# A change to a kernel

A Trainium2 kernel in raw Bass. Each change is traced through the code before it is run; then its result is given, and at the end why.

## The inputs

From the reference program:

~~~python
kernel_name = 'mk_lm_tower_d1_tok_ids768_r4_e2d473'
~~~

The reference program's inputs, by name, type and shape:

~~~text
x: int32 [16, 256]
L0_tok_emb: float32 [8000, 192]
L0_tok_Wq: float32 [192, 768]
L0_tok_bq: float32 [768]
L0_tok_Wk: float32 [192, 768]
L0_tok_bk: float32 [768]
L0_tok_Wv: float32 [192, 768]
L0_tok_bv: float32 [768]
L0_tok_Wo: float32 [768, 192]
L0_tok_bo: float32 [192]
L0_tok_W1: float32 [192, 768]
L0_tok_b1: float32 [768]
L0_tok_W2: float32 [768, 192]
L0_tok_b2: float32 [192]
L0_tok_ln1_w: float32 [256, 192]
L0_tok_ln1_b: float32 [256, 192]
L0_tok_ln2_w: float32 [256, 192]
L0_tok_ln2_b: float32 [256, 192]
L0_attn_Wq: float32 [192, 192]
L0_attn_bq: float32 [192]
L0_attn_Wk: float32 [192, 192]
L0_attn_bk: float32 [192]
L0_attn_Wv: float32 [192, 192]
L0_attn_bv: float32 [192]
L0_attn_Wpk: float32 [192, 192]
L0_attn_bpk: float32 [192]
L0_attn_Wpv: float32 [192, 192]
L0_attn_bpv: float32 [192]
L0_ffn_ln1_g: float32 [192]
L0_ffn_ln1_b: float32 [192]
L0_ffn_qkv_w: float32 [192, 576]
L0_ffn_qkv_b: float32 [576]
L0_ffn_proj_w: float32 [192, 192]
L0_ffn_proj_b: float32 [192]
L0_ffn_ln2_g: float32 [192]
L0_ffn_ln2_b: float32 [192]
L0_ffn_gate_w: float32 [192, 8]
L0_ffn_w1: float32 [8, 192, 768]
L0_ffn_b1: float32 [8, 768]
L0_ffn_w2: float32 [8, 768, 192]
L0_ffn_b2: float32 [8, 192]
~~~

## The kernel

This version passes the check below. Parts that the changes do not touch are left out, as marked.

~~~python
import concourse.bass as bass
from concourse import mybir
from contextlib import ExitStack
P = 128
B, S, D, H = 16, 256, 192, 768
V = 8000
C = 96
CK = (C, C + 1)
NT = S // P
HC = H // P
HEADS, HD = 12, 16
NJ = 3
NE = 8
CHUNK = 32
# ... lines 15 to 28 stand in the diff
            "S0b", "S0a", "m0", "E0b", "E0a", "S1b", "o0", "S1a", "m1", "E1b", "E1a", "S2b", "o1", "S2a", "m2", "E2b", "E2a",
            "o2", "proj", "x2T", "logit", "rank"]
ACT_STEPS = ["yT", "v1", "p1", "y1T", "gelu", "hT", "v2", "pv", "e2", "wT",
             "xT", "v3", "qk1", "P0b", "P0a", "P1b", "P1a", "P2b", "P2a", "x2T"]
POOL_STEPS = ["idx", "r1", "r2", "r3", "r4", "r5", "base"]
DVE_STEPS = ["y", "q1", "max1", "p1T", "rr", "R1", "bs1", "mv1", "sq1", "st1", "nv1", "ve1", "z1", "y1",
             "R2", "bs2", "mv2", "sq2", "st2", "nv2", "ve2", "z2", "y2",
             "bs3", "mv3", "ve3", "h", "ph", "q2", "prod", "sc", "t1", "nm", "mr1", "t2", "mr2", "sel", "w",
             "den", "rden", "real", "u", "hn", "bs4", "mv4", "ve4", "x3", "qk0", "qk2",
# ... lines 38 to 44 stand in the diff
        "proj", "x2", "x2T", "logit", "rank"]
TURNS = (["xT", "y", "qk", "yT", "S0b", "q1", "S0a", "s1", "m0", "E0", "p1T", "S1b", "a1", "o0", "stat1", "S1a", "y1", "y1T",
          "m1", "E1", "f", "S2b", "stat2", "o1", "y2", "h", "S2a", "h_ph", "m2", "E2", "q2", "o2", "s2", "topk1", "proj",
          "topk2", "x2", "w", "x2T", "logit", "sum", "rank", "x3"])
class At:
    def __init__(self, names):
        self.names, self.next = names, {s: 0 for s in SLOTS}
# ... lines 52 to 57 left out
def block_kernel(nc, A, out):
    f32, i32, u32 = mybir.dt.float32, mybir.dt.int32, mybir.dt.uint32
# ... lines 60 to 63 left out
    with ctx:
        def sb(name, shape, dt=f32):
            return ctx.enter_context(nc.sbuf_tensor(name, shape, dt))
        def two(name, shape, dt=f32):
            return [sb(f"{name}_{s}", shape, dt) for s in SLOTS]
        def sem(name):
            return ctx.enter_context(nc.semaphore(name))
        const = sb("const", [P, sum(CONSTS.values())])
        K, at = {}, 0
# ... lines 73 to 75 left out
        ident = K["ident"]
# ... lines 77 to 83 left out
        e_at = [[h_ * sum(e_sizes) + sum(e_sizes[:i]) for i in range(5)] for h_ in range(2)]
        e_w1, e_w2, e_b1, e_b2 = ([arena[:, e_at[h_][i]:e_at[h_][i + 1]] for h_ in range(2)] for i in range(4))
        bo_row, b2_row = sb("bo_row", [C + 1, D]), sb("b2_row", [C + 1, D])
        a_wq, a_wk, a_wpk = (sb(f"a_{x}", [C, 2, D + 1]) for x in ("wq", "wk", "wpk"))
        m_qk1, m_qk2, m_qpk = (sb(f"m_{x}", [C + 1, 2, D + 1]) for x in ("qk1", "qk2", "qpk"))
        m_vo, m_ff = sb("m_vo", [C + 1, 2, D]), sb("m_ff", [C + 1, 2, D])
        w_v2, w_pv = sb("w_v2", [C + 1, 2, D]), sb("w_pv", [C + 1, 2, D])
        w_qk = sb("w_qk", [C + 1, 2, 2 * NJ * P])
        w_v3 = sb("w_v3", [C + 1, 2, D])
        w_proj = sb("w_proj", [P, NJ, D])
        w_gate = sb("w_gate", [C, 2, NE])
        ln1w, ln1b, ln2w, ln2b = (sb(f"ln{x}", [P, NT * D]) for x in ("1w", "1b", "2w", "2b"))
        affine = sb("affine", [C, 2, 4])
# ... lines 97 to 109 stand in the diff
        keys = [early[s][:, 0:NJ * 4 * S].rearrange("p (j i n) -> p j i n", j=NJ, i=4) for s in SLOTS]
        pP, pT = ([early[s][:, (2 * k) * S:(2 * k + 2) * S].rearrange("p (t n) -> p t n", t=NT) for s in SLOTS] for k in range(2))
        pr, qT = ([early[s][0:C + 1, (2 * k) * S:(2 * k + 2) * S].rearrange("p (c n) -> p c n", c=2) for s in SLOTS]
                  for k in range(2, 4))
        sc, sr = ([early[s][:, 8 * S + k * 3 * P:8 * S + (k + 1) * 3 * P] for s in SLOTS] for k in range(2))
        g_f = [early[s][:, 8 * S + 6 * P:] for s in SLOTS]
        vv, pv = two("vv", [P, NT, D]), two("pv", [P, NT, D])
        queries = two("queries", [P, NJ, S])
        vx = two("vx", [P, NT, HEADS, 32])
        prob = two("prob", [P, NT, 4, S])
        mb = two("mb", [P, NT, P])
        sh = two("sh", [P, S])
        on = two("on", [P, NJ, S])
        sm = two("sm", [P, 96])
        top = two("top", [P, 2 * NT, 8])
        ix = two("ix", [P, NT, 8], u32)
        oh = two("oh", [P, 2, NT, NE])
        rk = two("rk", [P, 2, NT, NE])
        lg = two("lg", [P, NT, NE])
        cnt = two("cnt", [P, NT, NE])
# ... lines 130 to 146 stand in the diff
        consts_loaded = sem("consts_loaded")
        tower_loaded = sem("tower_loaded")
        fold_mm = sem("fold_products_in_psum")
        fold_cp = sem("fold_products_copied")
        pool_preset, dve_preset = sem("pool_preset"), sem("dve_preset")
        pe_done = [sem(f"pe_done_{s}") for s in SLOTS]
        act_done = [sem(f"act_done_{s}") for s in SLOTS]
        dve_done = [sem(f"dve_done_{s}") for s in SLOTS]
        pool_done = [sem(f"pool_done_{s}") for s in SLOTS]
        gathered = [sem(f"gathered_{s}") for s in SLOTS]
# ... lines 157 to 175 stand in the diff
                for par in range(2):
                    e = pair * 2 + par
                    count = eng.value_load(steps_of[0:1, bass.ds(e, 1)], min_val=1, max_val=B * S // STEP)
                    before = eng.value_load(steps_of[0:1, bass.ds(e + NE, 1)], min_val=0, max_val=MAX_STEPS - 1)
                    if first is not None:
                        first(par, e, before)
                    with eng.Fori(0, count) as t:
                        body(par, e, t, before + t)
        def total_steps(eng):
            return (eng.value_load(steps_of[0:1, NE - 1:NE], min_val=1, max_val=B * S // STEP)
                    + eng.value_load(steps_of[0:1, 2 * NE - 1:2 * NE], min_val=0, max_val=MAX_STEPS - 1))
        def staggered(eng, chain, now):
            running_chain, stage = {}, {}
            def half(late, early, n_late, n_early):
                if late is not None:
                    now[late] = n_late
                if early is not None:
                    now[early] = n_early
                    running_chain[early] = chain(early)
                    stage[early] = next(running_chain[early])
                for name in TURNS:
                    s = late if name in LATE else early
                    if s is not None and stage[s] == name:
                        stage[s] = next(running_chain[s], None)
            half(None, 0, None, 0)
            with eng.Fori(0, ROUNDS - 1) as n:
                half(0, 1, n, n)
# ... lines 203 to 208 stand in the diff
        rest = [(w_v2, "w_v2"), (w_pv, "w_pv"), (w_qk, "w_qk"), (w_v3, "w_v3"), (w_proj, "w_proj"), (w_gate, "w_gate"),
                (ln1w, "ln1w"), (ln1b, "ln1b"), (ln2w, "ln2w"), (ln2b, "ln2b"), (affine, "affine")]
        block = ctx.enter_context(nc.Block())
        @block.sync
        def _(sp):
            sp.dma_start(ids[:], A["ids"]).then_inc(consts_loaded, 16)
            sp.dma_start(const[:], A["const"]).then_inc(consts_loaded, 16)
            for dst, name in tower:
                if name in ("bo", "b2"):
                    sp.dma_start(dst[C:C + 1, :], A[name]).then_inc(tower_loaded, 16)
                else:
                    sp.dma_start(dst[:], A[name]).then_inc(tower_loaded, 16)
            for dst, name in rest:
                if name.startswith("w_") and name not in ("w_proj", "w_gate"):
                    sp.dma_start(dst[0:C, 0, :], A[name][0:C, :]).then_inc(loaded, 16)
                    sp.dma_start(dst[:, 1, :], A[name][C:2 * C + 1, :]).then_inc(loaded, 16)
# ... lines 225 to 253 stand in the diff
        def products(lhsT, rhs, n_chunks, width):
            for half in range(2):
                for k in range(n_chunks):
# ... lines 257 to 263 left out
        def _(pe):
            pe.wait_ge(tower_loaded, 16 * len(tower))
            for k, (lhsT, rhs, n_chunks, width, _, _) in enumerate(folds):
# ... lines 267 to 269 left out
            pe.wait_ge(fold_cp, len(folds))
            pe.wait_ge(loaded, n_loaded)
            pe.wait_ge(consts_loaded, 32)
# ... lines 273 to 279 stand in the diff
                                                   v[:, t, c * C:(c + 1) * C], ident)
                return last
            def project_T(s, w, act, bank):
# ... lines 283 to 288 left out
            def project(s, w, act, bank, rows=CK, width=D):
# ... lines 290 to 295 left out
            now = {}
            def dve(s, name):
                pe.wait_ge(dve_done[s], dve_at.after(now[s], name))
            def act(s, name):
                pe.wait_ge(act_done[s], act_at.after(now[s], name))
            def chain(s):
# ... lines 302 to 306 left out
                project_T(s, m_qk1, xT, 1).then_inc(pe_done[s], pe_at.step(s, "q1"))
                project(s, m_vo, xT, 2).then_inc(pe_done[s], pe_at.step(s, "v1"))
# ... lines 309 to 338 left out
                project(s, m_ff, xT, 3).then_inc(pe_done[s], pe_at.step(s, "f"))
# ... lines 340 to 354 left out
                project_T(s, m_qk2, xT, 2).then_inc(pe_done[s], pe_at.step(s, "q2"))
                project_T(s, m_qpk, xT, 3).then_inc(pe_done[s], pe_at.step(s, "q3"))
                project(s, w_v2, xT, 0).then_inc(pe_done[s], pe_at.step(s, "v2"))
# ... lines 358 to 382 left out
                last.then_inc(pe_done[s], pe_at.step(s, "sum"))
                yield "xT"
                dve(s, "x3")
                transposes(s, h, 0).then_inc(pe_done[s], pe_at.step(s, "xT"))
                yield "qk"
                act(s, "xT")
                project(s, w_v3, xT, 0).then_inc(pe_done[s], pe_at.step(s, "v3"))
# ... lines 390 to 449 left out
                dve(s, "x2")
                transposes(s, x2, 0).then_inc(pe_done[s], pe_at.step(s, "x2T"))
                yield "logit"
                act(s, "x2T")
                project(s, w_gate, xT, 2, rows=(C, C), width=NE).then_inc(pe_done[s], pe_at.step(s, "logit"))
# ... lines 455 to 457 left out
                nc.tensor.matmul(r[:, 0:NE], K["before"], cnt[s][:, 0, :], start=True, stop=True)
                nc.tensor.matmul(r[:, NE:2 * NE], K["before"], cnt[s][:, 1, :], start=True, stop=False)
                nc.tensor.matmul(r[:, NE:2 * NE], K["ones"], cnt[s][:, 0, :], start=False, stop=True)
                nc.tensor.matmul(r[:, 2 * NE:3 * NE], K["ones"], cnt[s][:, 0, :], start=True, stop=False)
# ... lines 462 to 474 stand in the diff
            def weights(par, e, g):
                pe.wait_ge(e_loaded, e * 64 + 64)
                pe.sem_inc(pe_passed, 1)
            def step(par, e, t, g):
                def up(k):
                    w = e_w1[par][0:C, :].rearrange("p (c n) -> p c n", c=2)
                    for c in range(2):
                        last = nc.tensor.matmul(ps[0][:, k % 4, 0:STEP], w[:, c, k * P:(k + 1) * P], eT[0:C, c, :],
                                                start=(c == 0), stop=(c == 1))
                    last.then_inc(h_psum, 1)
                def down(k):
                    pe.wait_ge(h_ready, g * HC + (k + 1))
                    w = e_w2[par].rearrange("p (c n) -> p c n", c=HC)
                    for t_ in range(NT):
# ... lines 489 to 495 stand in the diff
                    if k == 1:
                        pe.wait_ge(y_ready, g + 1)
                    down(k - 1)
                pe.wait_ge(x_loaded, g * 16 + 32)
                turn()
                down(HC - 1).then_inc(y_psum, 1)
            each_step(pe, step, weights)
        @block.scalar
        def _(act):
            act.wait_ge(loaded, n_loaded)
            now = {}
            def pe(s, name):
                act.wait_ge(pe_done[s], pe_at.after(now[s], name))
            def dve(s, name):
                act.wait_ge(dve_done[s], dve_at.after(now[s], name))
            def copy_T(s, name):
                pe(s, name)
                nc.scalar.copy(xT[s][0:C, :, :], ps[s][0:C, 0, :]).then_inc(act_done[s], act_at.step(s, name))
# ... lines 514 to 519 left out
            def chain(s):
# ... lines 521 to 549 left out
                nc.scalar.activation(small(s, 7), small(s, 5), ACT.Exp, bias=small(s, 1)).then_inc(
# ... lines 551 to 565 left out
                for j in range(NJ):
                    yield f"E{j}"
                    for t in (1, 0):
                        part = f"{j}{'ab'[t]}"
                        pe(s, "E" + part)
                        nc.scalar.activation(prob[s][:, t, :, :].rearrange("p i n -> p (i n)"),
                                             ps[s][:, 2 * t:2 * t + 2, :].rearrange("p i n -> p (i n)"), ACT.Exp,
                                             scale=HD ** -0.5).then_inc(act_done[s], act_at.step(s, "P" + part))
                yield "x2T"
                affine_T(s, "x2T", 2)
            staggered(act, chain, now)
            for s in SLOTS:
                dve(s, "dg")
            nc.scalar.activation(logit_gap[:], logit_gap[:], ACT.Exp).then_inc(gap_exp, 1)
            def weights(par, e, g):
                act.wait_ge(e_loaded, e * 64 + 64)
            def step(par, e, t, g):
                for k in range(HC):
                    act.wait_ge(h_psum, g * HC + (k + 1))
# ... lines 585 to 598 stand in the diff
                        out=emb[s][:, t, :], out_offset=None, in_=A["emb"],
                        in_offset=bass.IndirectOffsetOnAxis(ap=idx[s][:, t:t + 1].bitcast(u32), axis=0)).then_inc(gathered[s], 16)
            def load_expert(e, par):
                for dst, name in ((e_w1[par][0:C, :], "e_w1"), (e_w2[par], "e_w2"), (e_b1[par], "e_b1"), (e_b2[par], "e_b2")):
                    nc.gpsimd.dma_start(dst, A[name][bass.ds(e, 1), :, :].rearrange("e p n -> p (e n)")).then_inc(e_loaded, 16)
            pool.wait_ge(fold_cp, len(folds))
            for s in SLOTS:
                nc.gpsimd.tensor_copy(idx[s][:], ids[:, s * NT:(s + 1) * NT]).then_inc(pool_preset, 1)
# ... lines 607 to 612 stand in the diff
            def rsqrt(s, name, wait, at, width):
                dve(s, wait)
                nc.gpsimd.tensor_tensor(small(s, at + width, width), small(s, at, width), K["power"][:, 0:width],
                                        ALU.pow).then_inc(pool_done[s], pool_at.step(s, name))
            def chain(s):
                yield "y"
                dve(s, "y")
                nc.gpsimd.tensor_copy(idx[s][:], ids[:, bass.ds((now[s] + 1) * (2 * NT) + s * NT, NT)]).then_inc(
                    pool_done[s], pool_at.step(s, "idx"))
                pool.wait_ge(pool_done[s], pool_at.after(now[s], "idx"))
                pool.sem_inc(pool_passed, 1)
# ... lines 624 to 628 left out
                yield "y2"
                rsqrt(s, "r3", "ve3", 20, 2)
                yield "sum"
# ... lines 632 to 634 left out
                nc.gpsimd.tensor_tensor(base[:, bass.ds(now[s] * 2 + s, 1), :].rearrange("p b d -> p (b d)"), hn[s][:], x3[s][:],
                                        ALU.add).then_inc(pool_done[s], pool_at.step(s, "base"))
                yield "rank"
                dve(s, "slot")
                pool.sem_inc(pool_passed, 1)
                for k in range(2):
# ... lines 641 to 682 stand in the diff
                nc.vector.memset(xT[s][C:C + 1, :, :], 1.0)
                nc.vector.memset(phT[s][C:C + 1, :, :], 1.0)
                nc.vector.memset(small(s, 94), 0.0)
            dve.wait_ge(consts_loaded, 32)
            nc.vector.tensor_copy(running[:], K["region"]).then_inc(dve_preset, 1)
            for k, (_, _, _, width, dst, bias) in enumerate(folds):
                dve.wait_ge(fold_mm, k + 1)
                scale = float(D) ** -0.5 if k >= 3 else 1.0
                last = nc.vector.tensor_scalar(dst[:, :, 0:width], ps[0][0:C + 1, 0:2, 0:width], scale, None, ALU.mult)
                last.then_inc(fold_cp, 1)
                if bias is not None:
                    dve.wait_ge(fold_cp, k + 1)
                    nc.vector.tensor_tensor(dst[C:C + 1, 1, :], dst[C:C + 1, 1, :], bias[C:C + 1, :], ALU.add).then_inc(dve_preset, 1)
            dve.wait_ge(dve_preset, 3)
            dve.wait_ge(pool_preset, 1 + len(SLOTS))
            dve.wait_ge(loaded, n_loaded)
            now = {}
            def pe(s, name):
                dve.wait_ge(pe_done[s], pe_at.after(now[s], name))
            def act(s, name):
                dve.wait_ge(act_done[s], act_at.after(now[s], name))
            def pool(s, name):
                dve.wait_ge(pool_done[s], pool_at.after(now[s], name))
            def mark(ins, s, name):
                ins.then_inc(dve_done[s], dve_at.step(s, name))
            def link(ins, s, name):
                mark(ins, s, name)
                dve.wait_ge(dve_done[s], dve_at.after(now[s], name))
            def plain():
                dve.sem_inc(dve_passed, 1)
            def tile(x, s, t):
                return x[s][:, t * D:(t + 1) * D]
# ... lines 715 to 729 left out
            def norm2d_out(s, k, b, dst):
                pool(s, f"r{k}")
                dve.wait_ge(dve_done[s], dve_at.after(now[s], f"z{k}"))
                link(nc.vector.scalar_tensor_tensor(dst[s][:], z[s][:], small(s, 15), b[:], ALU.mult, ALU.add),
                     s, f"y{k}")
            def row_stats(s, k, src):
                for t in range(NT):
                    last = nc.vector.bn_stats(small(s, 32 + 6 * t, 6), tile(src, s, t))
                link(last, s, f"bs{k}")
                plain()
                for t in range(NT):
                    last = nc.vector.bn_aggr(small(s, 16 + 2 * t, 2), small(s, 32 + 6 * t, 6))
                link(last, s, f"mv{k}")
            def variances(s):
# ... lines 744 to 750 stand in the diff
                return (x[s][:, 0:P], x[s][:, P:3 * P])
            def chain(s):
                yield "y"
                dve.wait_ge(gathered[s], (now[s] + 1) * 32)
                mark(nc.vector.tensor_tensor(y[s][:], emb[s][:].rearrange("p t d -> p (t d)"), K["pos"], ALU.add), s, "y")
                yield "q1"
                pe(s, "q1")
                mark(nc.vector.tensor_copy(flat(qT[s]), ps[s][0:C + 1, 1, :]), s, "q1")
                yield "s1"
                pe(s, "s1")
                mark(nc.vector.tensor_reduce(small(s, 0, 2), ps[s][:, 3, :].rearrange("p (t n) -> p t n", t=NT),
# ... lines 762 to 798 left out
                dve.wait_ge(dve_done[s], dve_at.after(now[s], "ph"))
# ... lines 800 to 835 left out
                link(nc.vector.tensor_tensor(small(s, 54, 2), small(s, 54, 2), K["real"], ALU.mult), s, "real")
# ... lines 837 to 860 left out
                def maxima(j, t):
                    part = f"{j}{'ab'[t]}"
# ... lines 863 to 872 left out
                for j in range(NJ):
# ... lines 874 to 883 left out
                    mark(nc.vector.tensor_tensor(q, ps[s][:, 0, 0:S], q, ALU.add), s, f"qm{j}")
# ... lines 885 to 888 left out
                link(nc.vector.tensor_tensor(x3[s][:], ps[s][:, 1, 0:NT * D], x3[s][:], ALU.add), s, "xx")
                row_stats(s, 5, x3)
                mark(nc.vector.tensor_scalar(small(s, 20, 2), variances(s), LN_EPS, None, ALU.add), s, "ve5")
# ... lines 892 to 897 stand in the diff
                plain()
                for t in range(NT):
                    last = nc.vector.max(top[s][:, t, :], lg[s][:, t, :])
                link(last, s, "top")
                plain()
                for t in range(NT):
                    last = nc.vector.max_index(ix[s][:, t, :], top[s][:, t, :], lg[s][:, t, :])
# ... lines 905 to 910 stand in the diff
                link(last, s, "oh")
                mark(nc.vector.tensor_tensor(flat(cnt[s]), flat(oh[s][:, 0, :, :]), flat(oh[s][:, 1, :, :]), ALU.add), s, "cnt")
                mark(nc.vector.tensor_tensor(logit_gap[:, bass.ds(now[s] * 2 + s, 1), :].rearrange("p b t -> p (b t)"), top[s][:, 0:NT, 1], top[s][:, 0:NT, 0], ALU.subtract), s, "dg")
                yield "rank"
                pe(s, "rank")
                link(nc.vector.tensor_tensor(pos_e[s][:], ps[s][:, 3, 0:NT * NE].rearrange("p (t e) -> p t e", t=NT),
                                             running[:].unsqueeze(1).to_broadcast([P, NT, NE]), ALU.add), s, "pos")
                link(nc.vector.tensor_tensor(running[:], ps[s][:, 3, NT * NE:3 * NE], running[:], ALU.add), s, "run")
                link(nc.vector.tensor_tensor(rk[s][:], oh[s][:], pos_e[s][:].unsqueeze(1).to_broadcast([P, 2, NT, NE]),
                                             ALU.mult), s, "pick")
# ... lines 921 to 951 stand in the diff
                last.then_inc(xT_ready, 1)
            def weights(par, e, g):
# ... lines 954 to 1002 stand in the diff
def constants(np):
    p = np.arange(P)[:, None]
    f = np.float32
    c = {"ident": np.eye(P), "ones": np.ones((P, P)), "mean": np.full((P, P), 1.0 / P), "before": p < np.arange(P)[None, :]}
    pos = np.arange(S, dtype=f)[:, None]
    i = np.arange(D, dtype=f)[None, :]
    ang = pos / np.power(f(10000.0), i / f(D))
    enc = np.where(np.arange(D)[None, :] % 2 == 0, np.sin(ang), np.cos(ang)).astype(f)
    c["pos"] = enc.reshape(NT, P, D).transpose(1, 0, 2).reshape(P, NT * D)
    s = np.arange(2 * P)[None, :]
    c["mask"] = np.concatenate([np.where(s[:, :P] < p, 0.0, MASKED), np.where((s >= p) & (s < p + P), 0.0, MASKED)], 1)
    c["seq"] = np.concatenate([s[:, :P] == p - 1, s == p + P - 1], 1)
    ph = np.zeros((P, S))
    for t in range(1, S):
        first = (t - 1) // CHUNK * CHUNK
        own = 0 if t <= P else P
        ph[first - own:t - own, t] = 1.0 / (t - first)
    c["phrase"] = ph
# ... lines 1021 to 1028 stand in the diff
    g = {k: np.ascontiguousarray(v) for k, v in inp.items()}
    f = np.float32
    rows = lambda w, b: np.concatenate([w, b[None, :]], 0)
    hid = lambda w: w.reshape(HC, P, -1).transpose(1, 0, 2)
    a = {"const": constants(np)}
    ids = np.zeros(((B + 2) * NT, P), np.int32)
    ids[:B * NT] = g["x"].reshape(B * NT, P)
# ... lines 1036 to 1038 left out
    a["t_wq"], a["t_wk"], a["t_wv"], a["t_w1"] = (hid(rows(g[t + w], g[t + b]).T) for w, b in
# ... lines 1040 to 1075 left out
~~~

## The check

Each version is built for the chip and then run in the instruction-level simulator with its race detector on. The run must end, and the outputs must be finite and agree with the reference within bounds. A version can fail by a data race, a semaphore race, a deadlock, NaN or inf, wrong values, a read of memory that it has not written, or a refusal by the build. The simulator fills memory that was never written with NaN and refuses most reads of bytes that still belong to an earlier tile.

## Change 1, to the kernel above

~~~diff
--- before.py
+++ after.py
@@ -15,14 +15,17 @@
 SLOTS = (0, 1)
 ROUNDS = B // len(SLOTS)
 STEP = 256
-REG = B * S + STEP
+REG = STEP + B * S
+ROW = D + 2
+RESULTS = 2 * B * S
 MAX_STEPS = 2 * B * S // STEP + NE
+BACK = 4
 MASKED = -1.0e30
 TAKEN = -3.0e38
 TAKEN_BELOW = -1.0e38
 LN_EPS = 1e-5
 CONSTS = {"ident": 128, "ones": 128, "mean": 128, "before": 128, "pos": 384, "mask": 384, "seq": 384,
-          "phrase": 256, "real": 2, "head": 4, "expert": 8, "region": 8, "row": 1, "power": 4}
+          "phrase": 256, "real": 2, "head": 4, "expert": 8, "region": 8, "place": B * NT, "idle": NT, "power": 4}
 PE_STEPS = ["yT", "q1", "v1", "s1", "p1T", "a1", "stat1", "y1T", "f", "stat2",
             "hT", "ph", "q2", "q3", "v2", "pv", "phr", "s2", "wT", "sum",
             "xT", "v3", "qk0", "qk1", "qk2",
@@ -38,7 +41,7 @@
              "max0b", "max0a", "qm0", "max1b", "sh0", "rc0", "on0", "max1a", "qm1",
              "max2b", "sh1", "rc1", "on1", "max2a", "qm2", "sh2", "rc2", "on2",
              "xx", "bs5", "mv5", "ve5", "x2", "lg", "top", "ix", "ixf", "oh", "cnt", "dg",
-             "pos", "run", "pick", "slotf", "slot", "slots"]
+             "pos", "run", "pick", "slotf", "slot"]
 EARLY = ["y", "yT", "q1", "s1", "p1T", "a1", "stat1", "y1", "y1T", "f", "stat2", "y2", "h", "h_ph", "q2", "s2",
          "topk1", "topk2", "w", "sum", "x3"]
 LATE = ["xT", "qk", "S0b", "S0a", "m0", "E0", "S1b", "o0", "S1a", "m1", "E1", "S2b", "o1", "S2a", "m2", "E2", "o2",
@@ -97,13 +100,11 @@
         base = sb("base", [P, B, NT * D])
         gates = sb("gates", [P, B, NT, 2])
         logit_gap = sb("logit_gap", [P, B, NT])
-        place = sb("place", [P, B, 2 * NT])
-        place_t, place_s = sb("place_t", [P, B * 2 * NT]), sb("place_s", [P, B * 2 * NT])
-        slot_of = sb("slot_of", [P, B, 2 * NT], u32)
         running = sb("running", [P, NE])
         emb = two("emb", [P, NT, D])
         idx = two("idx", [P, NT], i32)
-        y, z, y2, h, hn, x3, x2 = (two(x, [P, NT * D]) for x in ("y", "z", "y2", "h", "hn", "x3", "x2"))
+        y, z, y2, h, hn, x3 = (two(x, [P, NT * D]) for x in ("y", "z", "y2", "h", "hn", "x3"))
+        x2 = two("x2", [P, NT, ROW])
         xT = two("xT", [C + 1, 2, S])
         phT = two("phT", [C + 1, 2, S])
         early = two("early", [P, 8 * S + 6 * P + NT * D])
@@ -130,17 +131,18 @@
         pos_e = two("pos_e", [P, NT, NE])
         slots = two("slots", [P, 2 * NT], u32)
         ps = [ctx.enter_context(nc.psum_tensor(f"ps{s}", [P, 4, 512], f32)) for s in SLOTS]
-        dram_x = nc.dram_tensor("expert_rows", [NE * REG, D], f32, kind="Internal").ap()
-        dram_y = nc.dram_tensor("expert_results", [MAX_STEPS * STEP, D], f32, kind="Internal").ap()
-        zeros = sb("zeros", [P, D])
-        pad = sb("pad", [P, 2 * NE], u32)
+        dram_x = nc.dram_tensor("expert_rows", [NE * REG, ROW], f32, kind="Internal").ap()
+        dram_y = nc.dram_tensor("expert_results", [RESULTS + 2 * STEP, D], f32, kind="Internal").ap()
+        idle = sb("idle", [P, NT, ROW])
         table = sb("table", [P, 4 * NE])
-        steps_of = sb("steps_of", [P, 2 * NE], i32)
-        ex, eT, eh, ey = h[0], xT[0], prob[0], y[0]
+        steps_of = sb("steps_of", [P, 3 * NE], i32)
+        ex = early[0][:, 0:NT * ROW].rearrange("p (t w) -> p t w", w=ROW)
+        eT, ey = xT[0], y[0]
         eh = prob[0][:].rearrange("p t i n -> p (t i) n")
-        back = [prob[1][:].rearrange("p t i n -> p (t i n)")[:, s * 4 * D:(s + 1) * 4 * D].rearrange("p (k d) -> p k d", d=D)
-                for s in SLOTS]
-        final = z
+        goes = sb("goes", [P, NT, 2])
+        goes_f, goes_to = sb("goes_f", [P, NT]), sb("goes_to", [P, NT], u32)
+        back = [early[1][:, k * 4 * D:(k + 1) * 4 * D].rearrange("p (t x) -> p t x", t=NT) for k in range(BACK)]
+        final = [x[s] for x in (z, y2) for s in SLOTS]
         def small(s, at, n=1):
             return sm[s][:, at:at + n]
         loaded = sem("weights_loaded")
@@ -157,19 +159,15 @@
         scattered = [sem(f"scattered_{s}") for s in SLOTS]
         stored = sem("stored")
         dve_passed, pool_passed, pe_passed = sem("dve_passed"), sem("pool_passed"), sem("pe_passed")
-        ranked, padded, padded_at = sem("counts_ready"), sem("padding_written"), sem("padding_places_ready")
+        ranked, idle_written = sem("counts_ready"), sem("idle_rows_written")
         e_loaded = sem("expert_weights_loaded")
         x_loaded, x_turned, xT_ready = sem("x_loaded"), sem("x_turned"), sem("xT_ready")
         h_psum, h_ready, y_psum, y_ready = sem("h_psum"), sem("h_ready"), sem("y_psum"), sem("y_ready")
-        y_stored, y_free = sem("y_stored"), sem("y_free")
-        v_chain, y_zeroed, placed = sem("vector_chain"), sem("y_zeroed"), sem("result_places_ready")
-        back_there = [sem(f"back_there_{s}") for s in SLOTS]
-        back_free = [sem(f"back_free_{s}") for s in SLOTS]
-        back_idx = sem("back_idx")
+        y_scattered, y_free, goes_done = sem("y_scattered"), sem("y_free"), sem("goes_done")
+        v_chain = sem("vector_chain")
+        back_there, back_free, summed, final_stored, final_free = (
+            [sem(f"{x}_{k}") for k in range(BACK)] for x in ("back_there", "back_free", "summed", "final_stored", "final_free"))
         gap_exp = sem("gap_exp")
-        summed = [sem(f"summed_{s}") for s in SLOTS]
-        final_stored = [sem(f"final_stored_{s}") for s in SLOTS]
-        final_free = [sem(f"final_free_{s}") for s in SLOTS]
         def each_step(eng, body, first=None):
             eng.wait_ge(ranked, 1)
             with eng.Fori(0, NE // 2) as pair:
@@ -203,6 +201,8 @@
                 half(1, 0, n, n + 1)
             half(0, 1, ROUNDS - 1, ROUNDS - 1)
             half(1, None, ROUNDS - 1, None)
+        def by_tile(x, s):
+            return x2[s][:, :, 0:D] if x is x2 else x[s][:].rearrange("p (t d) -> p t d", d=D)
         pe_at, act_at, dve_at, pool_at = At(PE_STEPS), At(ACT_STEPS), At(DVE_STEPS), At(POOL_STEPS)
         tower = [(t_wq, "t_wq"), (t_wk, "t_wk"), (t_wv, "t_wv"), (t_wo, "t_wo"), (t_w1, "t_w1"), (t_w2, "t_w2"),
                  (bo_row, "bo"), (b2_row, "b2"), (a_wq, "a_wq"), (a_wk, "a_wk"), (a_wpk, "a_wpk")]
@@ -225,29 +225,33 @@
                 else:
                     sp.dma_start(dst[:], A[name]).then_inc(loaded, 16)
             sp.wait_ge(pool_preset, 1)
-            sp.dma_start(dram_y.rearrange("(p r) d -> p r d", p=P),
-                         zeros[:].unsqueeze(1).to_broadcast([P, MAX_STEPS * STEP // P, D])).then_inc(y_zeroed, 16)
+            for e in range(NE):
+                sp.dma_start(dram_x[e * REG:e * REG + STEP, :].rearrange("(t p) w -> p t w", p=P),
+                             idle[:]).then_inc(idle_written, 16)
             for s in SLOTS:
                 sp.wait_ge(scattered[s], 64 * ROUNDS)
-            sp.wait_ge(padded, 16 * 2 * NE)
+            first_row = {}
+            def find_rows(par, e, g):
+                first_row[par] = sp.value_load(steps_of[0:1, bass.ds(e + 2 * NE, 1)], min_val=0, max_val=NE * REG - STEP)
             def load_rows(par, e, t, g):
-                sp.wait_ge(x_turned, g + 1)
-                sp.dma_start(ex[:].rearrange("p (t d) -> p t d", d=D),
-                             dram_x[bass.ds(e * REG + t * STEP, STEP), :].rearrange("(t p) d -> p t d", p=P)).then_inc(x_loaded, 16)
-            each_step(sp, load_rows)
-            sp.wait_ge(x_turned, total_steps(sp) + 1)
-            sp.dma_start(ex[:].rearrange("p (t d) -> p t d", d=D),
-                         dram_x[0:STEP, :].rearrange("(t p) d -> p t d", p=P)).then_inc(x_loaded, 16)
-            with sp.Fori(0, ROUNDS) as n:
-                for s in SLOTS:
-                    sp.wait_ge(summed[s], n + 1)
-                    sp.dma_start(out[bass.ds(n * 2 + s, 1), :, :].rearrange("b (t p) d -> p (b t) d", p=P),
-                                 final[s][:].rearrange("p (t d) -> p t d", d=D)).then_inc(final_stored[s], 16)
-                for s in SLOTS:
-                    sp.wait_ge(final_stored[s], (n + 1) * 16)
-                    sp.sem_inc(final_free[s], 1)
+                sp.wait_ge(xT_ready, g + 1)
+                row = nc.s_assert_within(first_row[par] + t * STEP, 0, NE * REG - STEP, skip_runtime_bounds_check_because=(
+                    "an expert's steps end at the last row of its region and begin at the idle rows at the earliest"))
+                sp.dma_start(ex, dram_x[bass.ds(row, STEP), :].rearrange("(t p) w -> p t w", p=P)).then_inc(x_loaded, 16)
+            each_step(sp, load_rows, find_rows)
+            sp.wait_ge(xT_ready, total_steps(sp) + 1)
+            sp.dma_start(ex, dram_x[0:STEP, :].rearrange("(t p) w -> p t w", p=P)).then_inc(x_loaded, 16)
+            with sp.Fori(0, B // BACK) as n:
+                for k in range(BACK):
+                    sp.wait_ge(summed[k], n + 1)
+                    sp.dma_start(out[bass.ds(n * BACK + k, 1), :, :].rearrange("b (t p) d -> p (b t) d", p=P),
+                                 final[k][:].rearrange("p (t d) -> p t d", d=D)).then_inc(final_stored[k], 16)
+                for k in range(BACK):
+                    sp.wait_ge(final_stored[k], (n + 1) * 16)
+                    sp.sem_inc(final_free[k], 1)
+            for k in range(BACK):
+                sp.wait_ge(final_stored[k], B // BACK * 16)
             for s in SLOTS:
-                sp.wait_ge(final_stored[s], ROUNDS * 16)
                 sp.wait_ge(gathered[s], 32 * (ROUNDS + 1))
             sp.wait_ge(e_loaded, 64 * (NE + 1))
         n_loaded = 16 * (len(rest) + 4)
@@ -273,7 +277,7 @@
             pe.wait_ge(pool_preset, 1 + len(SLOTS))
             pe.wait_ge(dve_preset, 3)
             def transposes(s, src, bank):
-                v = src[s][:].rearrange("p (t d) -> p t d", d=D)
+                v = by_tile(src, s)
                 for c in range(2):
                     for t in range(NT):
                         last = nc.tensor.transpose(ps[s][0:C, bank, c * S + t * P:c * S + (t + 1) * P],
@@ -462,13 +466,11 @@
                 nc.tensor.matmul(r[:, 2 * NE:3 * NE], K["ones"], cnt[s][:, 1, :], start=False,
                                  stop=True).then_inc(pe_done[s], pe_at.step(s, "rank"))
             staggered(pe, chain, now)
-            pe.sem_inc(x_turned, 1)
-            rows = ex[:].rearrange("p (t d) -> p t d", d=D)
             def turn():
                 for c in range(2):
                     for t in range(NT):
                         last = nc.tensor.transpose(ps[1][0:C, 2, c * S + t * P:c * S + (t + 1) * P],
-                                                   rows[:, t, c * C:(c + 1) * C], ident)
+                                                   ex[:, t, c * C:(c + 1) * C], ident)
                 last.then_inc(x_turned, 1)
             pe.wait_ge(x_loaded, 16)
             turn()
@@ -489,7 +491,7 @@
                         last = nc.tensor.matmul(ps[1][:, t_, 0:D], eh[:, k, t_ * P:(t_ + 1) * P], w[:, k, :],
                                                 start=(k == 0), stop=(k == HC - 1))
                     return last
-                pe.wait_ge(xT_ready, g + 1)
+                pe.wait_ge(xT_ready, g + 2)
                 up(0)
                 for k in range(1, HC):
                     up(k)
@@ -585,14 +587,21 @@
                     nc.scalar.activation(eh[:, k, :], ps[0][:, k % 4, 0:STEP], ACT.Gelu,
                                          bias=e_b1[par][:, k:k + 1]).then_inc(h_ready, 1)
             each_step(act, step, weights)
+            act.wait_ge(y_scattered, total_steps(act) * 32)
+            with act.Fori(0, B // BACK) as n:
+                for k in range(BACK):
+                    act.wait_ge(back_free[k], n + 1)
+                    act.dma_start(back[k], dram_y[bass.ds((n * BACK + k) * (2 * S), 2 * S), :].rearrange(
+                        "(t p x) d -> p t (x d)", t=NT, p=P)).then_inc(back_there[k], 16)
         @block.gpsimd
         def _(pool):
             for s in SLOTS:
                 nc.gpsimd.memset(vx[s][:], 1.0)
                 last = nc.gpsimd.memset(mb[s][:], 0.0)
-            last = nc.gpsimd.memset(zeros[:], 0.0)
-            last.then_inc(pool_preset, 1)
+            nc.gpsimd.memset(idle[:], 0.0).then_inc(pool_passed, 1)
+            pool.wait_ge(pool_passed, 1)
             pool.wait_ge(consts_loaded, 32)
+            nc.gpsimd.tensor_copy(idle[:, :, D], K["idle"]).then_inc(pool_preset, 1)
             def gather(s):
                 for t in range(NT):
                     nc.gpsimd.indirect_dma_start(
@@ -607,6 +616,7 @@
                 pool.wait_ge(pool_preset, 2 + s)
                 gather(s)
             load_expert(0, 0)
+            pool.wait_ge(idle_written, 16 * NE)
             now = {}
             def dve(s, name):
                 pool.wait_ge(dve_done[s], dve_at.after(now[s], name))
@@ -641,42 +651,25 @@
                     for t in range(NT):
                         nc.gpsimd.indirect_dma_start(
                             out=dram_x, out_offset=bass.IndirectOffsetOnAxis(ap=slots[s][:, k * NT + t:k * NT + t + 1], axis=0),
-                            in_=x2[s][:, t * D:(t + 1) * D], in_offset=None).then_inc(scattered[s], 16)
+                            in_=x2[s][:, t, :], in_offset=None).then_inc(scattered[s], 16)
                 pool.wait_ge(scattered[s], (now[s] + 1) * 64)
                 pool.sem_inc(pool_passed, 1)
             staggered(pool, chain, now)
-            pool.wait_ge(y_zeroed, 16)
-            pool.wait_ge(padded_at, 1)
-            for k in range(2 * NE):
-                nc.gpsimd.indirect_dma_start(out=dram_x, out_offset=bass.IndirectOffsetOnAxis(ap=pad[:, k:k + 1], axis=0),
-                                             in_=zeros[:], in_offset=None).then_inc(padded, 16)
             pool.sem_inc(y_free, 1)
             def next_weights(par, e, g):
                 pool.wait_ge(y_psum, g + 1)
                 pool.sem_inc(pool_passed, 1)
                 load_expert((e + 1) % NE, 1 - par)
-            def store(par, e, t, g):
+            def scatter(par, e, t, g):
                 pool.wait_ge(y_ready, g + 2)
                 pool.sem_inc(pool_passed, 1)
-                row = nc.s_assert_within(g, 0, MAX_STEPS - 1, skip_runtime_bounds_check_because=(
-                    "the experts' steps sum to MAX_STEPS at most: two rows for each token and a part of a step for each expert"))
-                nc.gpsimd.dma_start(dram_y[bass.ds(row * STEP, STEP), :].rearrange("(t p) d -> p t d", p=P),
-                                    ey[:].rearrange("p (t d) -> p t d", d=D)).then_inc(y_stored, 16)
-                pool.wait_ge(y_stored, g * 16 + 16)
+                for t_ in range(NT):
+                    nc.gpsimd.indirect_dma_start(
+                        out=dram_y, out_offset=bass.IndirectOffsetOnAxis(ap=goes_to[:, t_:t_ + 1], axis=0),
+                        in_=ey[:, t_ * D:(t_ + 1) * D], in_offset=None).then_inc(y_scattered, 16)
+                pool.wait_ge(y_scattered, g * 32 + 32)
                 pool.sem_inc(y_free, 1)
-            each_step(pool, store, next_weights)
-            pool.wait_ge(placed, 1)
-            with pool.Fori(0, ROUNDS) as n:
-                for s in SLOTS:
-                    pool.wait_ge(back_free[s], n + 1)
-                    nc.gpsimd.tensor_copy(slots[s][:], slot_of[:, bass.ds(n * 2 + s, 1), :].rearrange("p b k -> p (b k)")).then_inc(
-                        back_idx, 1)
-                    pool.wait_ge(back_idx, n * 2 + s + 1)
-                    pool.sem_inc(pool_passed, 1)
-                    for k in range(2 * NT):
-                        nc.gpsimd.indirect_dma_start(out=back[s][:, k, :], out_offset=None, in_=dram_y,
-                                                     in_offset=bass.IndirectOffsetOnAxis(ap=slots[s][:, k:k + 1], axis=0)).then_inc(
-                            back_there[s], 16)
+            each_step(pool, scatter, next_weights)
         @block.vector
         def _(dve):
             for s in SLOTS:
@@ -744,7 +737,7 @@
                 return sm[s][:, 16:20].rearrange("p (t x) -> p t x", x=2)[:, :, 1]
             def standardise(dst, src, s, r):
                 for t in range(NT):
-                    last = nc.vector.tensor_scalar(tile(dst, s, t), tile(src, s, t), small(s, 16 + 2 * t), small(s, r + t),
+                    last = nc.vector.tensor_scalar(by_tile(dst, s)[:, t, :], tile(src, s, t), small(s, 16 + 2 * t), small(s, r + t),
                                                    ALU.subtract, ALU.mult)
                 return last
             def bands(x, s):
@@ -892,6 +885,7 @@
                 yield "x2"
                 pool(s, "r5")
                 mark(standardise(x2, x3, s, 22), s, "x2")
+                nc.vector.tensor_copy(x2[s][:, :, D], K["place"][:, bass.ds((now[s] * 2 + s) * NT, NT)])
                 yield "logit"
                 pe(s, "logit")
                 link(nc.vector.tensor_copy(flat(lg[s]), ps[s][:, 2, 0:NT * NE]), s, "lg")
@@ -905,6 +899,7 @@
                 link(last, s, "ix")
                 chosen = small(s, 56, 4).rearrange("p (k t) -> p k t", k=2)
                 link(nc.vector.tensor_copy(chosen, ix[s][:, :, 0:2].rearrange("p t k -> p k t")), s, "ixf")
+                nc.vector.tensor_copy(x2[s][:, :, D + 1], chosen[:, 0, :])
                 for k in range(2):
                     last = nc.vector.tensor_tensor(oh[s][:, k, :, :], K["expert"].unsqueeze(1).to_broadcast([P, NT, NE]),
                                                    chosen[:, k, :].unsqueeze(2).to_broadcast([P, NT, NE]), ALU.is_equal)
@@ -921,31 +916,29 @@
                 link(nc.vector.tensor_reduce(small(s, 60, 4), rk[s][:].rearrange("p k t e -> p (k t) e"), AX.X, ALU.add),
                      s, "slotf")
                 mark(nc.vector.tensor_copy(slots[s][:], small(s, 60, 4)), s, "slot")
-                mark(nc.vector.tensor_copy(place[:, bass.ds(now[s] * 2 + s, 1), :].rearrange("p b k -> p (b k)"), small(s, 60, 4)),
-                     s, "slots")
             staggered(dve, chain, now)
             v_links = [0]
             def link_v(ins):
                 v_links[0] += 1
                 ins.then_inc(v_chain, 1)
                 dve.wait_ge(v_chain, v_links[0])
-            for k in range(2):
-                last = nc.vector.tensor_scalar(table[:, k * NE:(k + 1) * NE], running[:], K["row"], float(k * P), ALU.add, ALU.add)
-            link_v(last)
-            nc.vector.tensor_copy(pad[:], table[:, 0:2 * NE]).then_inc(padded_at, 1)
-            link_v(nc.vector.tensor_tensor(table[:, 2 * NE:3 * NE], running[:], K["region"], ALU.subtract))
-            link_v(nc.vector.tensor_scalar(table[:, 3 * NE:4 * NE], table[:, 2 * NE:3 * NE], 1.0, float(STEP - 1), ALU.max,
-                                           ALU.add))
-            link_v(nc.vector.tensor_copy(steps_of[:, NE:2 * NE], table[:, 3 * NE:4 * NE]))
+            filled, steps_f, upto = (table[:, k * NE:(k + 1) * NE] for k in range(3))
+            link_v(nc.vector.tensor_tensor(filled, running[:], K["region"], ALU.subtract))
+            link_v(nc.vector.tensor_scalar(filled, filled, 1.0, float(STEP - 1), ALU.max, ALU.add))
+            link_v(nc.vector.tensor_copy(steps_of[:, NE:2 * NE], filled))
             link_v(nc.vector.tensor_scalar(steps_of[:, 0:NE], steps_of[:, NE:2 * NE], STEP.bit_length() - 1, None,
                                            ALU.logical_shift_right))
-            link_v(nc.vector.tensor_copy(table[:, 0:NE], steps_of[:, 0:NE]))
-            link_v(nc.vector.tensor_tensor_scan(table[:, NE:2 * NE], K["ones"][:, 0:NE], table[:, 0:NE], 0.0, ALU.mult, ALU.add))
-            link_v(nc.vector.tensor_tensor(table[:, 2 * NE:3 * NE], table[:, NE:2 * NE], table[:, 0:NE], ALU.subtract))
-            nc.vector.tensor_copy(steps_of[:, NE:2 * NE], table[:, 2 * NE:3 * NE]).then_inc(ranked, 1)
+            link_v(nc.vector.tensor_copy(steps_f, steps_of[:, 0:NE]))
+            link_v(nc.vector.tensor_tensor_scan(upto, K["ones"][:, 0:NE], steps_f, 0.0, ALU.mult, ALU.add))
+            link_v(nc.vector.tensor_tensor(upto, upto, steps_f, ALU.subtract))
+            link_v(nc.vector.scalar_tensor_tensor(filled, steps_f, float(-STEP), running[:], ALU.mult, ALU.add))
+            nc.vector.tensor_copy(steps_of[:, 2 * NE:3 * NE], filled)
+            nc.vector.tensor_copy(steps_of[:, NE:2 * NE], upto).then_inc(ranked, 1)
+            dve.sem_inc(xT_ready, 1)
             dve.sem_inc(y_ready, 1)
             def spread(g):
-                dve.wait_ge(x_turned, g + 2)
+                dve.wait_ge(x_turned, g + 1)
+                nc.vector.tensor_copy(goes[:], ex[:, :, D:ROW])
                 for c in range(2):
                     last = nc.vector.tensor_scalar(eT[0:C, c, :], ps[1][0:C, 2, c * S:(c + 1) * S], affine[:, c, 2:3],
                                                    affine[:, c, 3:4], ALU.mult, ALU.add)
@@ -954,49 +947,45 @@
                 dve.wait_ge(e_loaded, e * 64 + 64)
                 dve.sem_inc(dve_passed, 1)
             def step(par, e, t, g):
+                dve.wait_ge(xT_ready, g + 2)
+                dve.wait_ge(y_ready, g + 1)
+                dve.sem_inc(dve_passed, 1)
+                nc.vector.scalar_tensor_tensor(goes_f[:], goes[:, :, 1], K["expert"][:, bass.ds(e, 1)], goes[:, :, 0],
+                                               ALU.not_equal, ALU.add).then_inc(goes_done, 1)
+                dve.wait_ge(goes_done, g + 1)
                 spread(g + 1)
                 dve.wait_ge(y_psum, g + 1)
                 dve.wait_ge(y_free, g + 1)
                 nc.vector.tensor_tensor(ey[:].rearrange("p (t d) -> p t d", d=D), ps[1][:, 0:2, 0:D],
-                                        e_b2[par].unsqueeze(1).to_broadcast([P, NT, D]), ALU.add).then_inc(y_ready, 1)
+                                        e_b2[par].unsqueeze(1).to_broadcast([P, NT, D]), ALU.add)
+                nc.vector.tensor_copy(goes_to[:], goes_f[:]).then_inc(y_ready, 1)
             spread(0)
-            shift, jump = table[:, 3 * NE:4 * NE], table[:, 0:NE]
-            link_v(nc.vector.scalar_tensor_tensor(shift, table[:, 2 * NE:3 * NE], float(STEP), K["region"], ALU.mult,
-                                                  ALU.subtract))
-            link_v(nc.vector.tensor_tensor(jump[:, 1:NE], shift[:, 1:NE], shift[:, 0:NE - 1], ALU.subtract))
-            flat_place = place[:].rearrange("p b k -> p (b k)")
-            link_v(nc.vector.tensor_copy(place_s[:], flat_place))
-            for e in range(1, NE):
-                link_v(nc.vector.tensor_scalar(place_t[:], flat_place, float(e * REG), jump[:, e:e + 1], ALU.is_ge, ALU.mult))
-                link_v(nc.vector.tensor_tensor(place_s[:], place_s[:], place_t[:], ALU.add))
-            nc.vector.tensor_copy(slot_of[:].rearrange("p b k -> p (b k)"), place_s[:]).then_inc(placed, 1)
             dve.wait_ge(gap_exp, 1)
             link_v(nc.vector.tensor_scalar(gates[:, :, :, 1], logit_gap[:], 1.0, None, ALU.add))
             link_v(nc.vector.reciprocal(gates[:, :, :, 0], gates[:, :, :, 1]))
             link_v(nc.vector.tensor_tensor(gates[:, :, :, 1], logit_gap[:], gates[:, :, :, 0], ALU.mult))
             each_step(dve, step, weights)
-            for s in SLOTS:
-                dve.sem_inc(back_free[s], 1)
-                dve.sem_inc(final_free[s], 1)
-            with dve.Fori(0, ROUNDS) as n:
-                for s in SLOTS:
-                    b_ = n * 2 + s
-                    dve.wait_ge(back_there[s], (n + 1) * (16 * 2 * NT))
-                    for t in range(NT):
-                        acc = base[:, bass.ds(b_, 1), t * D:(t + 1) * D].rearrange("p b d -> p (b d)")
-                        g_ = gates[:, bass.ds(b_, 1), t, :].rearrange("p b k -> p (b k)")
-                        last = nc.vector.scalar_tensor_tensor(acc, back[s][:, t, :], g_[:, 0:1], acc, ALU.mult, ALU.add)
-                    last.then_inc(v_chain, 1)
-                    dve.wait_ge(v_chain, n * 2 + (v_links[0] + 1 + s))
-                    dve.wait_ge(final_free[s], n + 1)
-                    for t in range(NT):
-                        acc = base[:, bass.ds(b_, 1), t * D:(t + 1) * D].rearrange("p b d -> p (b d)")
-                        g_ = gates[:, bass.ds(b_, 1), t, :].rearrange("p b k -> p (b k)")
-                        last = nc.vector.scalar_tensor_tensor(final[s][:, t * D:(t + 1) * D], back[s][:, NT + t, :], g_[:, 1:2],
-                                                              acc, ALU.mult, ALU.add)
-                    last.then_inc(summed[s], 1)
-                    dve.wait_ge(summed[s], n + 1)
-                    dve.sem_inc(back_free[s], 1)
+            for k in range(BACK):
+                dve.sem_inc(back_free[k], 1)
+                dve.sem_inc(final_free[k], 1)
+            with dve.Fori(0, B // BACK) as n:
+                for k in range(BACK):
+                    b_ = n * BACK + k
+                    dve.wait_ge(back_there[k], (n + 1) * 16)
+                    dve.wait_ge(final_free[k], n + 1)
+                    for choice in range(2):
+                        for t in range(NT):
+                            g_ = gates[:, bass.ds(b_, 1), t, choice:choice + 1].rearrange("p b k -> p (b k)")
+                            acc = final[k][:, t * D:(t + 1) * D]
+                            old = base[:, bass.ds(b_, 1), t * D:(t + 1) * D].rearrange("p b d -> p (b d)") if choice == 0 else acc
+                            last = nc.vector.scalar_tensor_tensor(acc, back[k][:, t, choice * D:(choice + 1) * D], g_, old,
+                                                                  ALU.mult, ALU.add)
+                        if choice == 0:
+                            last.then_inc(v_chain, 1)
+                            dve.wait_ge(v_chain, n * BACK + (v_links[0] + 1 + k))
+                    last.then_inc(summed[k], 1)
+                    dve.wait_ge(summed[k], n + 1)
+                    dve.sem_inc(back_free[k], 1)
 def flat(x):
     x = x[:] if not isinstance(x, bass.AP) else x
     return x.rearrange("p a b -> p (a b)")
@@ -1021,8 +1010,9 @@
     c["real"] = np.stack([np.arange(P) > 0, np.ones(P)], 1)
     c["head"] = np.arange(P)[:, None] // 32 == np.arange(4)[None, :]
     c["expert"] = np.tile(np.arange(NE), (P, 1))
-    c["region"] = np.tile(np.arange(NE) * REG, (P, 1))
-    c["row"] = p
+    c["region"] = np.tile(np.arange(NE) * REG + STEP, (P, 1))
+    c["place"] = 2 * (np.arange(B * NT)[None, :] * P + p)
+    c["idle"] = RESULTS + 2 * (np.arange(NT)[None, :] * P + p)
     c["power"] = np.full((P, 4), -0.5)
     return np.concatenate([c[name].astype(f) for name in CONSTS], 1)
 def layouts(np, inp):
~~~

### Trace

1. The hunks in order.
   - Constants: REG = 4352, ROW = 194, RESULTS = 8192, BACK = 4; const columns `place` [32] and `idle` [2] replace `row`.
   - `slots` leaves DVE_STEPS.
   - place/slot_of buffers go; `x2` becomes [P,2,194].
   - dram_x gets 194 columns, dram_y 8704 rows; `idle`, `goes`, `goes_f`, `goes_to` are new; `ex` moves to early[0], `back` to early[1], `final` is z and y2.
   - Semaphores: idle_written, y_scattered, goes_done, and five lists of four.
   - `by_tile` is added.
   - SP writes idle rows, loads from `first_row`, stores four at a time.
   - PE: transposes through by_tile; x_turned loses its initial increment; xT_ready threshold is g + 2.
   - ACT loads `back`.
   - Pool: idle preset, expert scatter; the slot copy and gathers are removed.
   - DVE: two x2 columns, table, spread, step, final sum.
   - Host constants.

2. Do idle bytes exist before use? The Pool memset increments pool_passed, waited at 1; `consts_loaded` 32 is waited; the copy of `K["idle"]` increments pool_preset. SP waits pool_preset 1, then issues eight DMAs to rows e*4352..+255. Pool waits `idle_written, 16 * NE` = 128, the full total, before any x2 scatter. SP's reads follow `scattered`, hence follow idle_written.

3. Places in dram_x: region starts at e*4352+256. For n rows, running = start+n. With n = 0: max gives 1, +255 = 256, shift 8 gives 1 step; first row = start-256, all idle. n = 257: 512>>8 = 2 steps, first row = start-255. n = 4096: 4351>>8 = 16, first row = start, ending at start+4096 = (e+1)*4352. Every row read is written and within 34816 rows. The in-place chain through filled, steps_f and upto has `link_v` between each dependent pair. The copy into steps_of[16:24] is followed on the same FIFO engine by the copy carrying `ranked`.

4. Are the two extra x2 columns in time? Column D is copied after mark "x2", so PE may already be reading columns 0:192; bytes are disjoint. Column D+1 follows link "ixf". Both precede "slot" on DVE, and Pool waits `dve(s, "slot")` before scattering. For reuse, Pool waits scattered (now+1)*64 before its next round's r5, which DVE waits. Nothing overlaps.

5. Result indices: place = 2*(b*256+t*128+p), plus `not_equal` of the first-choice expert and e. First choice adds 0, second 1. Idle: 8192+2i plus 0 or 1, maximum 8192+510+1 = 8703 < 8704. One step's real rows belong to one expert, so no index repeats. Steps that share idle destinations are separated by `pool.wait_ge(y_scattered, g * 32 + 32)`. Values are exact in fp32. All 8192 real rows are written.

6. The expert pipeline by hand. DVE increments xT_ready to 1 after linked work that follows both slots' "rank"; SP loads step 0 (x_loaded 16); PE turns, x_turned 1; spread(0) waits 1, copies goes, writes eT, xT_ready 2. SP load 1 waits 2, so ex has been read by both PE and DVE. PE step 0 waits xT_ready 2, runs up/down, waits x_loaded 32, turns to x_turned 2; DVE spread(1) waits 2. In the middle, g = 10: load 10 waits 11, PE waits 12 and x_loaded 192. Last, T steps: SP's final load waits T+1 and is load T; PE's final turn waits 16(T+1), spread(T) waits x_turned T+1. The counts close without a cycle.

7. goes: DVE step g waits xT_ready g+2 and y_ready g+1, reads goes, waits `goes_done, g + 1` before spread(g+1) overwrites it. goes_f's former reader is covered by y_ready g+1. goes_to waits y_free g+1, which Pool gives after its scatters complete. ey is followed by the goes_to copy carrying y_ready; VectorE is FIFO. The operands are SBUF fp32 with a [P,1] pointer scalar, a legal form.

8. PSUM: the first turn writes ps[1] bank 2, last read by "lg"; x_loaded 16 comes through xT_ready 1, after that read. Later turns follow spread(g) by xT_ready g+2. Banks 0 and 1 are guarded by y_ready g+1. Banks do not collide.

9. Return path. ACT waits y_scattered T*32, the full total. Source `(t p x) d` over 512 rows gives x = 2; row 2*token+x lands at columns x*192. back[3] ends at 3072 of 3200 columns. n = 0, 1, 3: back_free 1, 2, 4; back_there 16, 32, 64. final_free the same. v_chain: links+1..+4, then +5..+8, last +16. The choice 0 to choice 1 read in place has that wait. SP stores wait summed n+1. early[1], z and y2 are out of use once the chain has ended.

10. Removed blocks and their waits: dropped Pool copies were waited by back_idx, which also showed that older Pool engine work was complete. Does anything still order Pool's last `base` write (b = 15) before DVE reads base? Lines 632-634 are left out, but no printed DVE line waits "base". In the printed code Pool goes on with scatters and `pool.sem_inc(y_free, 1)`, and DVE waits y_free; the data also passes y_scattered and back_there. For PE the Trainium skill warns that a bare increment does not show engine completion. However Pool's scatters are instructions whose descriptors the Q7 cores generate, behind base on a FIFO queue; core k finishes its share of base before it starts generating. Cores 0 and 1 generate, so cores 2 to 7 are not strictly covered. This remains the weak link, separated in time by the whole expert phase.

11. Space: removed 1024+768+64 = 1856 bytes; added idle 1552, x2 32, const 132, steps_of 32, goes 16, goes_f 8, goes_to 8 = 1780. The total falls. The `by_tile` forms give [P,2,192] for each user; `x is x2` compares the list itself, and callers pass it.

12. Weighing: the index arithmetic, step counts and buffer reuse close. The riskiest new access is SP's reload of ex while DVE reads its tag columns, closed by `sp.wait_ge(xT_ready, g + 1)`. The residual risk is a data race on base for the last batch, if Pool's following instructions and increment are not taken as ordering. The forecast is a pass, with B as the alternative.

Verdict before the run: it passes the check (chance of passing: 71 in 100).

### Result

The version failed with a data race.

~~~text
RaceCondition: Single-core race (core 0)
READ(base) without proper synchronization with prior op WRITE(base) which is Pool instruction #225, but this READ is only synchronized with Pool instructions through #224.
Prior Instruction I-2306 :  PL TensorTensor out=[dt.float32@base_set+5760:[[6144, 128], [1, 384]]] in=[dt.float32@hn_1_set:[[384, 128], [1, 384]], dt.float32@x3_1_set:[[384, 128], [1, 384]]] op=AluOpType.add  update:S[pool_done_1]++1
Current Instruction I-4041 : DVE TensorScalarPtr out=[dt.float32@y2_1_set:[[384, 128], [1, 192]]] in=[dt.float32@early_1_set+2304:[[3200, 128], [1, 192]], dt.float32@gates_set:R[DVE_tmp_4048][[64, 128], [1, 1]], dt.float32@base_set:R[DVE_tmp_4054][[6144, 128], [1, 192]]] op0=AluOpType.mult reverse0=False op1=AluOpType.add reverse1=False apply_transpose=False is_tensor_scalar_addr=False is_scalar_tensor_tensor=True is_tensor_tensor_scan=False negate_second_output=False 
~~~

## Trying a fix

Step 10 found this as the residual risk. Pool's `base` write at 5760 = 15 * 384 (batch 15, `pool_done_1`, instruction 225) is unordered with I-4041 into `y2_1`, since DVE is synchronized only through 224. A completion wait for `base` before the final sum is needed.

~~~diff
--- before.py
+++ after.py
@@ -966,4 +966,6 @@
             link_v(nc.vector.tensor_tensor(gates[:, :, :, 1], logit_gap[:], gates[:, :, :, 0], ALU.mult))
             each_step(dve, step, weights)
+            for s in SLOTS:
+                pool(s, "base")
             for k in range(BACK):
                 dve.sem_inc(back_free[k], 1)
~~~

After the staggered chains `now` is 7 for both slots, so each wait needs `base` of the last round, and `pool_done` rises no further. Pool reached both additions before its expert steps, so no cycle arises, and no space is used. The main risk is a second fault in the new return path, such as the `back` loads into `early[1]`, that this race hid. The printed waits cover those accesses, which favours a pass. Chance of passing: 85 in 100.

The patched version passed the check.

The pass confirms that a completion wait for `base` closes the reported race; the patched version was not run on a chip. It cures the fault and keeps the whole change. The run does not show that slot 0's wait is needed, since its last add comes earlier. By the printed code, the waits could also stand directly after `staggered(dve, chain, now)`; that placement was not run. The forecast's "The printed waits cover those accesses" rests partly on left-out lines.

## Why change 1 failed

In the passing kernel, the removed `tensor_copy(slots[s]...)` completed after the add, and its `back_idx` wait led to DVE through `back_there`. The checker credits neither the scatters nor `sem_inc(y_free, 1)` with completing the add.

Chip (not run): by the skill, an attached or drain increment shows completion, a bare one does not. The expert phase lies between, so actual harm is unclear.

The trace in hindsight. Step 10 noted that "no printed DVE line waits "base"". It then let "separated in time by the whole expert phase" weigh as order, and step 12 reduced the race to a residual risk. It left open that scatter DMAs and a bare increment on Pool might count as completion of an earlier add, although step 10 itself conceded that cores 2 to 7 are not covered. It also tied the warning about a bare increment to PE; the skill's reason is that the sequencer waits only for dispatch, which touches `pool.sem_inc(y_free, 1)` equally. Following y_free, y_scattered and back_there backwards meets no completion increment of the add or of a later Pool compute instruction. That missing link decides the case, and the patched version supplies it. The byte sums of step 11 and the counts of steps 3, 6 and 9 recount correctly.

To carry over. When a change removes an instruction whose completion was waited on, list every earlier write of the same engine that this wait also covered. For each later reader or overwriter elsewhere, find a wait that still rests on the completion of that write or of a later instruction of that engine. Elapsed time does not replace it, nor does a later DMA or a bare `sem_inc` that is issued without such a wait or an explicit drain before it.
